# A change to a kernel

A Trainium2 kernel in Tile. Each change is traced through the code before it is run; then its result is given, and at the end why.

## The inputs

The reference program's inputs, by name, type and shape:

~~~text
L0_attn_x: float32 [32, 256, 128]
L0_attn_norm_gamma: float32 [128]
L0_attn_norm_beta: float32 [128]
L0_attn_in_w: float32 [128, 768]
L0_attn_in_b: float32 [768]
L0_attn_conv_w: float32 [256, 1, 3]
L0_attn_conv_b: float32 [256]
L0_attn_A_log: float32 [256, 64]
L0_attn_B_p: float32 [256, 64]
L0_attn_C_p: float32 [256, 64]
L0_attn_D_p: float32 [256]
L0_attn_out_w: float32 [256, 128]
L0_attn_out_b: float32 [128]
L0_ffn_gate_w: float32 [16, 128]
L0_ffn_Wg: float32 [16, 256, 128]
L0_ffn_Wu: float32 [16, 256, 128]
L0_ffn_Wd: float32 [16, 128, 256]
L0_ffn_Ws_g: float32 [256, 128]
L0_ffn_Ws_u: float32 [256, 128]
L0_ffn_Ws_d: float32 [128, 256]
L1_attn_qkv_w: float32 [128, 384]
L1_attn_qkv_b: float32 [384]
L1_attn_gate_w: float32 [128, 128]
L1_attn_gate_b: float32 [128]
L1_attn_ln_g: float32 [128]
L1_attn_ln_b: float32 [128]
L1_ffn_gate_w: float32 [128, 8]
L1_ffn_gate_b: float32 [8]
L1_ffn_w1: float32 [8, 128, 512]
L1_ffn_b1: float32 [8, 512]
L1_ffn_w2: float32 [8, 512, 128]
L1_ffn_b2: float32 [8, 128]
L1_ffn_ws1: float32 [128, 512]
L1_ffn_bs1: float32 [512]
L1_ffn_ws2: float32 [512, 128]
L1_ffn_bs2: float32 [128]
L2_attn_W_dq: float32 [128, 32]
L2_attn_W_uq: float32 [32, 128]
L2_attn_W_dkv: float32 [128, 32]
L2_attn_W_uk: float32 [32, 128]
L2_attn_W_uv: float32 [32, 128]
L2_attn_W_o: float32 [128, 128]
L2_ffn_base_W: float32 [128, 128]
L2_ffn_base_b: float32 [128]
L2_ffn_shared_A: float32 [16, 128]
L2_ffn_shared_B: float32 [128, 16]
L2_ffn_routed_A: float32 [6, 16, 128]
L2_ffn_routed_B: float32 [6, 128, 16]
L2_ffn_router_W: float32 [6, 128]
L2_ffn_router_b: float32 [6]
L3_attn_W_in: float32 [128, 128]
L3_attn_b_in: float32 [128]
L3_attn_W_out: float32 [128, 128]
L3_attn_b_out: float32 [128]
L3_attn_decay: float32 []
L3_attn_mix: float32 []
L3_ffn_in_proj_w: float32 [384, 128]
L3_ffn_in_proj_b: float32 [384]
L3_ffn_out_proj_w: float32 [128, 128]
L3_ffn_out_proj_b: float32 [128]
L3_ffn_ln1_g: float32 [128]
L3_ffn_ln1_b: float32 [128]
L3_ffn_ln2_g: float32 [128]
L3_ffn_ln2_b: float32 [128]
L3_ffn_w_group: float32 [128, 4]
L3_ffn_b_group: float32 [4]
L3_ffn_w_expert: float32 [4, 128, 2]
L3_ffn_b_expert: float32 [4, 2]
L3_ffn_w1: float32 [8, 128, 256]
L3_ffn_b1: float32 [8, 256]
L3_ffn_w2: float32 [8, 256, 128]
L3_ffn_b2: float32 [8, 128]
~~~

## The kernel

This version passes the check below. Parts that the changes do not touch are left out, as marked.

~~~python
import itertools
from contextlib import ExitStack
import numpy as np
import concourse.bass as bass
import concourse.tile as tile
from concourse import mybir
from concourse.masks import make_identity
F32 = mybir.dt.float32
BF16 = mybir.dt.bfloat16
F32R = mybir.dt.float32r
AF = mybir.ActivationFunctionType
ALU = mybir.AluOpType
AX = mybir.AxisListType
PSUM = bass.MemoryType.PSUM
DRAM = bass.MemoryType.DRAM
P = 128
NB, SEQ, D = 32, 256, 128
NT = NB * SEQ // P
NBLK = NT // 4
LN_EPS = 1e-5
NEG = -1e30
class Ctx:
    def __init__(self, tc, ins, es):
        self.tc, self.nc, self.ins = tc, tc.nc, ins
        nc = self.nc
        self.cp = es.enter_context(tc.tile_pool(name="persist", bufs=1))
        cp = self.cp
        self.x = cp.tile([P, NT, D], F32, name="x_sb")
        self.ident = cp.tile([P, P], F32, name="ident")
        make_identity(nc, self.ident)
        self.ones = cp.tile([1, P], F32, name="ones_row")
        nc.gpsimd.memset(self.ones, 1.0)
    def pool(self, es, name, bufs=1, space=None):
        kw = {} if space is None else {"space": space}
        return es.enter_context(self.tc.tile_pool(name=name, bufs=bufs, **kw))
    def load(self, pool, name, src=None, shape=None, eng=None):
        src = self.ins[name] if src is None else src
        t = pool.tile(list(shape or src.shape), F32, name=f"w_{name}")
        (eng or self.nc.sync).dma_start(t, src)
        return t
    def load_bcast(self, pool, name, n):
        t = pool.tile([P, n], F32, name=f"b_{name}")
        self.nc.sync.dma_start(t, self.ins[name].partition_broadcast(P))
        return t
    def rsqrt(self, pool, v, tag):
        nc = self.nc
        shape = list(v.shape)
        r = pool.tile(shape, F32, name=f"r_{tag}")
        t = pool.tile(shape, F32, name=f"t_{tag}")
        nc.scalar.activation(t, v, AF.Sqrt)
        nc.vector.reciprocal(r, t)
        nc.vector.tensor_mul(t, r, r)
        nc.vector.tensor_mul(t, t, v)
        nc.vector.tensor_scalar(t, t, -0.5, 1.5, ALU.mult, ALU.add)
        nc.vector.tensor_mul(r, r, t)
        return r
    def ln_stats(self, pool, src, tag, double=False):
        nc = self.nc
        st = pool.tile([P, NT, 6], F32, name=f"st_{tag}")
        for j in range(NT):
            nc.vector.bn_stats(st[:, j, :], src[:, j, :])
        mean = pool.tile([P, NT], F32, name=f"mean_{tag}")
        dif = pool.tile([P, NT], F32, name=f"dif_{tag}")
        m2 = pool.tile([P, NT], F32, name=f"m2_{tag}")
# ... lines 65 to 70 left out
        ve = pool.tile([P, NT], F32, name=f"ve_{tag}")
# ... lines 72 to 75 left out
        v2 = pool.tile([P, NT], F32, name=f"v2_{tag}")
# ... lines 77 to 81 left out
        return mean, r, r2
    def normed(self, out, j, mean, r, src=None):
        src = self.x if src is None else src
        self.nc.vector.tensor_scalar(
            out, src[:, j, :], mean[:, j : j + 1], r[:, j : j + 1], ALU.subtract, ALU.mult
        )
    def transpose4(self, ps, xn):
        for i in range(4):
            self.nc.tensor.transpose(ps[:, i * P : (i + 1) * P], xn[:, i, :], self.ident)
    def block_rows(self, pool, name, n):
        nc = self.nc
        m = pool.tile([P, n], F32, name=name)
        nc.vector.tensor_reduce(
            m, self.ident.rearrange("p (n k) -> p n k", n=n), axis=AX.X, op=ALU.add
        )
        return m
    def softmax(self, pool, out, lg):
        nc = self.nc
        n, k = lg.shape[1:]
        m = pool.tile([P, n], F32, name=f"sm_{n}")
        nc.vector.tensor_reduce(m, lg, axis=AX.X, op=ALU.max)
        nc.vector.tensor_sub(out, lg, m.unsqueeze(2).to_broadcast([P, n, k]))
        nc.scalar.activation(out, out, AF.Exp)
        nc.vector.tensor_reduce(m, out, axis=AX.X, op=ALU.add)
        nc.vector.reciprocal(m, m)
        nc.vector.tensor_mul(out, out, m.unsqueeze(2).to_broadcast([P, n, k]))
    def causal(self, pool, name="tri"):
        nc = self.nc
        m = pool.tile([P, P], F32, name=name)
        nc.gpsimd.memset(m, 1.0)
        nc.gpsimd.affine_select(
            out=m, in_=m, pattern=[[1, P]], compare_op=ALU.is_ge, fill=0.0, base=0,
            channel_multiplier=-1,
        )
        return m
    def top(self, pool, v, count):
        nc = self.nc
        n, k = v.shape[1:]
        beat = pool.tile([P, n, k, k], F32, name=f"beat{k}")
# ... lines 121 to 128 left out
        m = pool.tile([P, n, k], F32, name=f"top{k}")
# ... lines 130 to 132 left out
    def to_channels(self, dst, pp, wk, stats, affine=None):
        nc = self.nc
        for blk in range(NBLK):
            xn = wk.tile([P, 4, D], F32, name="xn")
            for i in range(4):
                self.normed(xn[:, i, :], 4 * blk + i, *stats)
            t = pp.tile([P, 512], F32, name="t")
# ... lines 140 to 146 left out
def l0_attn(K):
    nc, ins = K.nc, K.ins
    DI, NS, KW = 256, 64, 384
    GC = 4
    with ExitStack() as es:
        sp = K.pool(es, "a0", 1)
        wk = K.pool(es, "a0w", 2)
# ... lines 154 to 157 left out
        cols = K.load(sp, "a0_cols")
        gamma, beta = cols[:, 0:1], cols[:, 1:2]
        bias_v, bias_g, d_p = cols[:, 2:4], cols[:, 4:6], cols[:, 6:8]
        hT = sp.tile([P, NB, SEQ + 2], F32, name="hT")
        u = sp.tile([P, DI, 2, NB], F32, name="u")
# ... lines 163 to 165 left out
        kpad = [dram.tile([P, KW], F32, name=f"kpad{c}") for c in range(2)]
# ... lines 167 to 174 left out
        tt = sp.tile([P, SEQ], F32, name="tt")
# ... lines 176 to 179 left out
        kk = sp.tile([P, 2, KW], F32, name="kk")
        nc.gpsimd.memset(kk, 0.0)
        def impulse(c):
            acc = kk[:, c, 0:SEQ]
            for n in range(NS):
                e = kw.tile([P, SEQ], F32, name="e")
                last = nc.scalar.activation(e, tt, AF.Exp, scale=a_t[:, c, n : n + 1])
                nc.vector.scalar_tensor_tensor(
                    acc, e, b_t[:, c, n : n + 1], acc, ALU.mult, ALU.add
                )
            k0 = kk[:, c, SEQ - 1 : SEQ]
            nc.vector.tensor_add(k0, k0, d_p[:, c : c + 1])
            nc.sync.dma_start(kpad[c], kk[:, c, :])
            return last.ins
        exps = impulse(0)
        with ExitStack() as ks:
            kp = K.pool(ks, "a0k", 1)
            cw = kp.tile([P, 3, DI], F32, name="cw")
            nc.sync.dma_start(cw, ins["a0_conv_w"].partition_broadcast(P))
            wc = sp.tile([P, 3, DI], F32, name="wc")
# ... lines 200 to 202 left out
            brow = sp.tile([4, DI], F32, name="brow")
            cwr = kp.tile([4, DI], F32, name="cwr")
            inb = kp.tile([4, DI], F32, name="inb")
# ... lines 206 to 210 left out
            valid = sp.tile([4, SEQ], F32, name="valid")
# ... lines 212 to 217 left out
        with ExitStack() as ps:
# ... lines 219 to 221 left out
            for blk in range(NBLK):
                xn = wk.tile([P, 4, D], F32, name="xn")
                x0 = wk.tile([P, 4, D], F32, name="x0")
# ... lines 225 to 227 left out
                t = pt.tile([P, 512], F32, name="t")
# ... lines 229 to 235 left out
                for b in (2 * blk, 2 * blk + 1):
                    up = pu.tile([P, 2, DI], F32, name="up")
# ... lines 238 to 252 left out
        with ExitStack() as ps:
            tp = K.pool(ps, "a0tp", 4)
            py = K.pool(ps, "a0py", 3, PSUM)
            for g in range(DI // 8):
                yp = py.tile([P, 8, 2 * NB], F32, name="yp")
                for q in range(8 // GC):
                    c0 = g * 8 + q * GC
                    tz = tp.tile([P, GC, SEQ], F32, name="tz")
# ... lines 261 to 278 left out
        with ExitStack() as ps:
# ... lines 280 to 283 left out
            for blk in range(NBLK):
                z = gw.tile([P, 2, 512], F32, name="z")
                rhs = hT[:, 2 * blk : 2 * blk + 2, 1 : SEQ + 1]
                for c in range(2):
                    yT = py.tile([P, 512], F32, name="yT")
# ... lines 289 to 293 left out
                    v = pg.tile([P, 512], F32, name="v")
                    g = pg.tile([P, 512], F32, name="g")
# ... lines 296 to 301 left out
                    sv = gw.tile([P, 512], F32, name="sv")
                    sg = gw.tile([P, 512], F32, name="sg")
# ... lines 304 to 314 left out
                o = po.tile([P, 4, D], F32, name="o")
# ... lines 316 to 326 left out
def l0_ffn(K):
    nc, ins = K.nc, K.ins
    NE, CAP, F = 16, 32, 256
    ES = NE * CAP
    with ExitStack() as es:
        sp = K.pool(es, "f0", 1)
        xn = sp.tile([P, NT, D], F32, name="xn")
        idx = sp.tile([P, 4, CAP], F32, name="idx")
        tab = sp.tile([P, 4, 2, 8, 4], F32, name="tab")
# ... lines 336 to 340 left out
        same_e = sp.tile([P, NE], F32, name="same_e")
# ... lines 342 to 344 left out
        sel_b = sp.tile([P, 8, P], F32, name="sel_b")
# ... lines 346 to 350 left out
        rep = sp.tile([64, 2, 4, CAP], F32, name="rep")
# ... lines 352 to 356 left out
        tok = sp.tile([P, 2], F32, name="tok")
# ... lines 358 to 361 left out
        pos = sp.tile([P, SEQ], F32, name="pos")
# ... lines 363 to 366 left out
        with ExitStack() as ts:
            xp = K.pool(ts, "f0x", 1)
            wk = K.pool(ts, "f0w", 2)
            xnT = xp.tile([P, NBLK, 512], F32, name="xnT")
            sc = xp.tile([P, 2, NB, NE], F32, name="sc")
            with ExitStack() as ps:
                pt = K.pool(ps, "f0pt", 2, PSUM)
                pl = K.pool(ps, "f0pl", 1, PSUM)
                lg = pl.tile([P, 2, NB, NE], F32, name="lg")
                for blk in range(NBLK):
                    for j in range(4 * blk, 4 * blk + 4):
                        K.normed(xn[:, j, :], j, mean, r)
                    t = pt.tile([P, 512], F32, name="t")
# ... lines 380 to 392 left out
            def choose(q):
                t = pt.tile([P, SEQ], F32, name="st")
# ... lines 395 to 399 left out
                s = wk.tile([P, SEQ], F32, name="s")
                nc.vector.tensor_copy(s, t)
                vi = wk.tile([P, 2, CAP], F32, name="vi")
                iu = wk.tile([P, CAP], mybir.dt.uint32, name="iu")
                for k in range(CAP // 8):
# ... lines 405 to 407 left out
                    if k < CAP // 8 - 1:
                        nxt = wk.tile([P, SEQ], F32, name="s")
# ... lines 410 to 413 left out
                vt = pt.tile([64, P], F32, name="vt")
                nc.tensor.transpose(vt, vi.rearrange("p k s -> p (k s)"), K.ident)
                vs = wk.tile([64, P], F32, name="vs")
                nc.vector.tensor_copy(vs, vt)
                o = pt.tile([P, 2, P], F32, name="st")
# ... lines 419 to 423 left out
                own = wk.tile([P, 64, 4], F32, name="own")
# ... lines 425 to 431 left out
            def shared(blk):
                h = wk.tile([P, 2, 512], F32, name="h")
                for c in range(2):
                    g = pg.tile([P, 512], F32, name="g")
                    u = pg.tile([P, 512], F32, name="u")
# ... lines 437 to 441 left out
                o = po.tile([P, 4, D], F32, name="o")
# ... lines 443 to 454 left out
        xs = K.pool(es, "f0s", 1).tile([P, 4, NB, 4, CAP], F32, name="xs")
        ew = K.pool(es, "f0e", 3)
        def expert(e):
            return (
                K.load(ew, "f0_wg", ins["f0_wg"][e]),
                K.load(ew, "f0_wu", ins["f0_wu"][e]),
                K.load(ew, "f0_wd", ins["f0_wd"][e].rearrange("(c p) d -> p c d", p=P), [P, 2, D]),
            )
        experts = [expert(0), expert(1)]
        with ExitStack() as ps:
# ... lines 465 to 467 left out
            for q in range(4):
                bd = gw.tile([P, NE, CAP], F32, name="bd")
# ... lines 470 to 473 left out
                for b8 in range(8):
                    b = 8 * q + b8
                    ib = pi.tile([P, ES], F32, name="ib")
# ... lines 477 to 480 left out
                    xg = px.tile([P, ES], F32, name="xg")
                    for h in range(2):
                        pick = gw.tile([P, ES], F32, name=f"pick{h}")
# ... lines 484 to 493 left out
        with ExitStack() as ps:
# ... lines 495 to 497 left out
            for e in range(NE):
# ... lines 499 to 501 left out
                for hb in range(2):
                    xe = xs[:, e // 4, 16 * hb : 16 * hb + 16, e % 4, :]
                    h = hw.tile([P, 2, 512], F32, name="h")
                    for c in range(2):
                        g = pg.tile([P, 512], F32, name="g")
                        u = pg.tile([P, 512], F32, name="u")
# ... lines 508 to 512 left out
                    o = po.tile([P, 512], F32, name="o")
# ... lines 514 to 516 left out
        with ExitStack() as ps:
# ... lines 518 to 520 left out
            for b in range(NB):
                t = pt.tile([P, 4, D], F32, name="t")
                eo = bw.tile([P, 4, D], F32, name="eo")
                put = bw.tile([P, 4, SEQ], F32, name="put")
# ... lines 525 to 533 left out
                o = po.tile([P, 2, D], F32, name="o")
# ... lines 535 to 542 left out
def l1_attn(K):
    nc, ins = K.nc, K.ins
    with ExitStack() as es:
        sp = K.pool(es, "a1", 1)
        wk = K.pool(es, "a1w", 3)
        w = K.load(sp, "a1_w")
        wq, wkk, wv, wg = (w[:, i * D : (i + 1) * D] for i in range(4))
        bv = K.load(sp, "a1_bv")
        cols = K.load(sp, "a1_cols")
        bq, bk, bg, gamma, beta = (cols[:, i : i + 1] for i in range(5))
        mean, _, r2 = K.ln_stats(sp, K.x, "a1", double=True)
        xnT = sp.tile([P, NBLK, 512], F32, name="xnT")
        kg = sp.tile([P, NBLK, 512], F32, name="kg")
        tri = K.causal(sp)
        mask = sp.tile([P, 3, P], F32, name="mask")
# ... lines 558 to 560 left out
        vs = [sp.tile([P, 4, D + 1], F32, name=f"v{i}") for i in range(2)]
        for v in vs:
            nc.gpsimd.memset(v[:, :, D : D + 1], 1.0)
        with ExitStack() as ps:
# ... lines 565 to 567 left out
            for blk in range(NBLK):
                gp = pk.tile([P, 512], F32, name="gp")
                kp = pk.tile([P, 512], F32, name="kp")
                nc.tensor.matmul(gp, wg, xnT[:, blk, :], start=True, stop=True)
                nc.tensor.matmul(kp, wkk, xnT[:, blk, :], start=True, stop=True)
                sg = wk.tile([P, 512], F32, name="sg")
                nc.scalar.activation(sg, gp, AF.Sigmoid, bias=bg)
                nc.vector.scalar_tensor_tensor(kg[:, blk, :], kp, bk, sg, ALU.add, ALU.mult)
        with ExitStack() as ps:
# ... lines 577 to 580 left out
            for blk in range(NBLK):
                qp = pq.tile([P, 512], F32, name="qp")
                nc.tensor.matmul(qp, wq, xnT[:, blk, :], start=True, stop=True)
                q = wk.tile([P, 512], F32, name="q")
                k = wk.tile([P, 512], F32, name="k")
                qr = wk.tile([P, 512], F32, name="qr")
# ... lines 587 to 594 left out
                vp = pv.tile([P, 4, D], F32, name="vp")
# ... lines 596 to 604 left out
                for b in range(2):
                    c = b * SEQ
                    at = pa.tile([P, 3, P], F32, name="at")
# ... lines 608 to 614 left out
                    a = wk.tile([P, 3, P], F32, name="a")
                    nc.vector.tensor_mul(a, at, mask)
                    o = po.tile([P, 2, D + 1], F32, name="o")
# ... lines 618 to 623 left out
                    den = wk.tile([P, 2], F32, name="den")
# ... lines 625 to 631 left out
def l1_ffn(K):
    nc, ins = K.nc, K.ins
    NE, F = 8, 512
    FC = F // P
    with ExitStack() as es:
        sp = K.pool(es, "f1", 1)
        ew = K.pool(es, "f1e", 2)
        def expert(e):
            return (
                K.load(ew, "f1_w1", ins["f1_w1"][e]),
                K.load(ew, "f1_w2", ins["f1_w2"][e].rearrange("(c p) d -> p c d", p=P), [P, FC, D]),
            )
# ... lines 644 to 649 left out
        xnT = sp.tile([P, NBLK, 512], F32, name="xnT")
        cmb = sp.tile([P, NT, NE + 1], F32, name="cmb")
        cmbT = sp.tile([NE + 1, NBLK, 512], F32, name="cmbT")
        nc.gpsimd.memset(cmb, 1.0)
        with ExitStack() as ps:
# ... lines 655 to 659 left out
            lp = pl.tile([P, NT, NE], F32, name="lp")
# ... lines 661 to 668 left out
            lg = cp.tile([P, NT, NE], F32, name="lg")
            nc.scalar.copy(lg, lp)
            top = K.top(cp, lg, 2)
            m = cp.tile([P, NT], F32, name="m")
# ... lines 673 to 681 left out
            for blk in range(NBLK):
                t = pp.tile([NE + 1, 512], F32, name="ct")
# ... lines 684 to 689 left out
        for e in range(NE + 1):
# ... lines 691 to 693 left out
            for blk in range(NBLK):
                h = hw.tile([P, FC, 512], F32, name="h")
                for c in range(FC):
                    hp = ph.tile([P, 512], F32, name="hp")
# ... lines 698 to 700 left out
                    nc.scalar.activation(
                        h[:, c, :], hp, AF.Gelu, bias=b1[:, e * FC + c : e * FC + c + 1]
                    )
                o = po.tile([P, 4, D], F32, name="o")
                for i in range(4):
                    for c in range(FC):
                        nc.tensor.matmul(
                            o[:, i, :], h[:, c, i * P : (i + 1) * P], w2[:, c, :],
                            start=c == 0, stop=c == FC - 1 and e < NE,
                        )
                    if e == NE:
                        nc.tensor.matmul(
                            o[:, i, :], cmbT[:, blk, i * P : (i + 1) * P], b2,
                            start=False, stop=True,
                        )
                if e == NE:
# ... lines 717 to 725 left out
HEADS, HD = 16, 8
PAIRS = HEADS // 2
ONE = HD
LEAD = 12
RING = 4
TOP = 48
def attention(K, es, tag, rows, wq, wk, wv, qb, kb, bv, wo, bo, dst, causal):
    nc = K.nc
    sp = K.pool(es, tag + "s", 1)
    xp = K.pool(es, tag + "x", 2)
    hp = K.pool(es, tag + "h", 2)
    wp = K.pool(es, tag + "w", 2)
    ep = K.pool(es, tag + "e", 8)
    dp = K.pool(es, tag + "d", 3, DRAM)
    ps = K.pool(es, tag + "ps", 2, PSUM)
# ... lines 741 to 743 left out
    val = [sp.tile([P, 2, HEADS, 32], F32, name=f"val{i}") for i in range(RING)]
# ... lines 745 to 747 left out
    keys = [sp.tile([P, PAIRS, SEQ], F32R, name=f"k{i}") for i in range(RING)]
    qs = [sp.tile([P, PAIRS, SEQ], F32R, name=f"q{i}") for i in range(RING)]
    for k, q in zip(keys, qs):
        nc.gpsimd.memset(k.bitcast(F32), 1.0)
        nc.gpsimd.memset(q.bitcast(F32), 0.0)
    nh = 3 if causal else 4
    used = nh * P
    spans = [(0, P), (P, used)] if causal else [(0, SEQ), (SEQ, used)]
    hide = {}
    if causal:
        eye = sp.tile([P, P], BF16, name="eye")
        nc.vector.tensor_copy(eye, K.ident)
        for name, sign in (("q", 1), ("k", -1)):
            hide[name] = sp.tile([P, 2, P], BF16, name=f"hide{name}")
            nc.gpsimd.memset(hide[name], 0.0)
            nc.gpsimd.affine_select(
                out=hide[name], in_=hide[name], pattern=[[0, 2], [-sign, P]],
                compare_op=ALU.is_ge, fill=NEG, base=0, channel_multiplier=sign,
            )
    def cover(t, name):
        nc.tensor.matmul(
            t.rearrange("p (n q) -> p n q", n=3)[:, 0:3:2, :], eye, hide[name],
            start=False, stop=True,
        )
    xT_of, tops, exps, out_of, on_of, oT_of = {}, {}, {}, {}, {}, {}
    def turn(b):
        x = rows(b)
        t = pm.tile([P, SEQ], F32, name="m")
        for h in range(2):
            nc.tensor.transpose(t[:, h * P : (h + 1) * P], x[:, h, :], K.ident)
        xT_of[b] = xp.tile([P, SEQ], F32, name="xT")
        nc.scalar.copy(xT_of[b], t)
    def project(b):
        t = pm.tile([P, 2, SEQ], F32, name="m")
        for i, w in enumerate((wq, wk)):
            nc.tensor.matmul(t[:, i, :], w, xT_of[b], start=True, stop=True)
        for i, (bias, to) in enumerate(((qb, qs[b % RING]), (kb, keys[b % RING]))):
            half = [hp.tile([P, SEQ], F32R, name=f"half{n}") for n in range(2)]
            hi, lo = half
            if bias is None:
                nc.scalar.copy(hi, t[:, i, :])
                nc.vector.tensor_sub(lo, t[:, i, :], hi.bitcast(F32))
            else:
                nc.scalar.activation(hi, t[:, i, :], AF.Identity, bias=bias)
                nc.vector.scalar_tensor_tensor(
                    lo, t[:, i, :], bias, hi.bitcast(F32), ALU.add, ALU.subtract
                )
            d = dp.tile([2, 2, P, SEQ], F32, name=f"d{i}")
            for n in range(2):
                nc.sync.dma_start(
                    (d[n] if i == 0 else d[:, n]).rearrange("r p s -> p r s"),
                    half[n].bitcast(F32).unsqueeze(1).to_broadcast([P, 2, SEQ]),
                )
            d = d.rearrange("m n (c j p) s -> j (m n c) p s", j=2, p=PAIRS)
            for j in range(2):
                nc.sync.dma_start(to[64 * j : 64 * j + 4 * HD].bitcast(F32), d[j])
    def contents(b):
        xT = xT_of.pop(b)
        t = pm.tile([P, 2, P], F32, name="m")
        if bv is not None:
            nc.tensor.matmul(
                t, K.ones, bv.unsqueeze(1).to_broadcast([1, 2, P]), start=True, stop=False
            )
        for h in range(2):
            nc.tensor.matmul(
                t[:, h, :], xT[:, h * P : (h + 1) * P], wv,
                start=bv is None, stop=bv is None or h == 1,
            )
        nc.scalar.copy(val[b % RING][:, :, :, 0:HD], t.rearrange("p h (n c) -> p h n c", c=HD))
    def highs(b, p, j):
        q, k = qs[b % RING], keys[b % RING]
        if j == 1:
            out_of["s"] = ps.tile([P, 2, 512], F32, name="s")
        s = out_of["s"]
        r = slice(64 * j, 64 * j + TOP)
        for h, (lo, hi) in enumerate(spans):
            nc.tensor.matmul(
                s[:, j, lo:hi], q[r, p, h * P : (h + 1) * P], k[r, p, 0 : hi - lo],
                start=h == 0, stop=not causal and h == 1,
            )
            yield
        if causal:
            cover(s[:, j, 0:used], "q")
        yield
    def maxima(b, p):
        if p == 0:
            tops[b] = wp.tile([P, 3 if causal else 2, 2, PAIRS], F32, name="top")
        n = 3 if causal else 2
        nc.vector.tensor_reduce(
            tops[b][:, :, :, p].rearrange("q h j -> q j h"),
            out_of["s"][:, :, 0:used].rearrange("q j (h k) -> q j h k", h=n), axis=AX.X,
            op=ALU.max, negate=True,
        )
    def lower(b):
        top = tops.pop(b)
        if causal:
            nc.vector.tensor_tensor(top[:, 1], top[:, 1], top[:, 2], ALU.min)
        cut = wp.tile([P, 2, 2, HEADS], F32, name="cut")
        high = wp.tile([P, 2, HEADS], F32R, name="high")
        top = top[:, 0:2].rearrange("q h j p -> q h (j p)")
        nc.vector.tensor_copy(high, top)
        nc.vector.tensor_copy(cut[:, :, 0, :], high.bitcast(F32))
        nc.vector.tensor_sub(cut[:, :, 1, :], top, high.bitcast(F32))
        t = pm.tile([2 * HEADS, 2, P], F32, name="m")
        for h in range(2):
            nc.tensor.transpose(
                t[:, h, :], cut[:, h].rearrange("q i n -> q (i n)"), K.ident
            )
        row = wp.tile([2 * HEADS, SEQ], F32R, name="row")
        nc.vector.tensor_copy(row, t.rearrange("n h q -> n (h q)"))
        for i in range(2):
            for j in range(2):
                r = i * HEADS + j * PAIRS
                at = 64 * j + TOP + i
                nc.sync.dma_start(
                    qs[b % RING][at : at + 1].bitcast(F32), row[r : r + PAIRS].bitcast(F32)
                )
    def weights(b, p, j):
        q, k = qs[b % RING], keys[b % RING]
        r = slice(64 * j, 64 * j + 64)
        t = pt.tile([P, used], F32, name="t")
        for kh in range(2):
            late = kh * P if causal else 0
            nc.tensor.matmul(
                t[:, kh * SEQ : kh * SEQ + SEQ - late], k[r, p, kh * P : (kh + 1) * P],
                q[r, p, late:SEQ], start=kh == 0, stop=not causal and kh == 1,
            )
            yield
        if causal:
            cover(t, "k")
        e = exps[2 * p + j] = ep.tile([P, used], F32, name="e")
        nc.scalar.activation(e, t, AF.Exp)
        yield
    def values(b, g, kh):
        if kh == 0 and g == 0:
            out_of[b] = xp.tile([P, 4, SEQ], F32, name="out")
        if kh == 0 and g % 2 == 0:
            out_of[b, 0] = pa.tile([P, 2, SEQ], F32, name="o")
        o = out_of[b, 0][:, g % 2]
        late = kh * P if causal else 0
        for i in range(4):
            nc.tensor.matmul(
                o[32 * i : 32 * i + 32, late:SEQ], val[b % RING][:, kh, 4 * g + i, :],
                exps[4 * g + i][:, kh * SEQ : kh * SEQ + SEQ - late],
                start=kh == 0, stop=kh == 1, tile_position=(0, 32 * i),
            )
        if kh and g % 2:
            nc.scalar.copy(out_of[b][:, g - 1 : g + 1, :], out_of.pop((b, 0)))
    def heads(b, h):
        t = pm.tile([P, 4, P], F32, name="m")
        for g in range(4):
            nc.tensor.transpose(t[:, g, :], out_of[b][:, g, h * P : (h + 1) * P], K.ident)
        t = t.rearrange("p g (i c) -> p (g i) c", c=32)
        rec = wp.tile([P, HEADS], F32, name="rec")
        on = on_of[b, h] = wp.tile([P, HEADS, HD], F32, name="on")
        nc.vector.reciprocal(rec, t[:, :, ONE])
        nc.vector.tensor_mul(on, t[:, :, 0:HD], rec.unsqueeze(2).to_broadcast([P, HEADS, HD]))
    def back(b, h):
        if h == 0:
            oT_of[b] = wp.tile([P, SEQ], F32, name="oT")
        else:
            out_of.pop(b)
        t = pm.tile([P, P], F32, name="m")
        nc.tensor.transpose(t, on_of.pop((b, h)).rearrange("p n c -> p (n c)"), K.ident)
        nc.scalar.copy(oT_of[b][:, h * P : (h + 1) * P], t)
    def join(b):
        oT = oT_of.pop(b)
        t = pm.tile([P, 2, P], F32, name="m")
        if bo is not None:
            nc.tensor.matmul(
                t, K.ones, bo.unsqueeze(1).to_broadcast([1, 2, P]), start=True, stop=False
            )
        for h in range(2):
            nc.tensor.matmul(
                t[:, h, :], oT[:, h * P : (h + 1) * P], wo,
                start=bo is None, stop=bo is None or h == 1,
            )
        y = dst[:, 2 * b : 2 * b + 2, :]
        nc.vector.tensor_add(y, y, t)
    total = NB * PAIRS
    def step(t):
        b, p = t // PAIRS, t % PAIRS
        now = 0 <= t < total
        a = t + LEAD
        for j in range(2):
            both = [weights(b, p, j)] if now else []
            if a < total:
                both.append(highs(a // PAIRS, a % PAIRS, 1 - j))
            for _ in itertools.zip_longest(*both):
                pass
        if a < total:
            maxima(a // PAIRS, a % PAIRS)
        v = t - 2
        if 0 <= v < total:
            values(v // PAIRS, v % PAIRS // 2, v % 2)
        ahead, known = b + RING - 1, (a - 1) // PAIRS
        fetch = RING <= ahead < NB
        before = 1 <= b <= NB
        if p == 0 and fetch:
            turn(ahead)
        if p == 1 and fetch:
            project(ahead)
        if p == 2 and before:
            heads(b - 1, 0)
        if p == 3 and before:
            back(b - 1, 0)
        if p == 3 and fetch:
            contents(ahead)
        if a % PAIRS == 0 and 0 <= known < NB:
            lower(known)
        if p == 5 and before:
            heads(b - 1, 1)
        if p == 6 and before:
            back(b - 1, 1)
        if p == 7 and before:
            join(b - 1)
    with K.tc.manual_schedule(engines={nc.tensor.engine, nc.scalar.engine, nc.vector.engine}):
        for b in range(RING):
# ... lines 966 to 968 left out
        for t in range(-LEAD, total + PAIRS):
            step(t)
def l2_attn(K):
    nc, ins = K.nc, K.ins
    DC = 32
    with ExitStack() as es:
        sp = K.pool(es, "a2", 1)
        xw = K.pool(es, "a2x", 2)
        wo = K.load(sp, "a2_wo")
        w = sp.tile([P, 3, P], F32, name="wqkv")
        mean, r = K.ln_stats(sp, K.x, "a2")
        with ExitStack() as ps:
            wp = K.pool(ps, "a2w", 1)
            pp = K.pool(ps, "a2p", 1, PSUM)
            up = K.load(wp, "a2_up")
            down = K.load(wp, "a2_down", ins["a2_down"].rearrange("n r d -> r n d"), [DC, 2, D])
            t = pp.tile([P, 3, P], F32, name="t")
            for n, i in ((0, 0), (1, 1), (2, 1)):
                nc.tensor.matmul(
                    t[:, n, :], down[:, i, :], up[:, n * P : (n + 1) * P], start=True, stop=True
                )
            nc.vector.tensor_scalar_mul(w[:, 0, :], t[:, 0, :], HD**-0.5)
            nc.vector.tensor_copy(w[:, 1:3, :], t[:, 1:3, :])
        def rows(b):
            xn = xw.tile([P, 2, D], F32, name="xn")
            for i in range(2):
                j = 2 * b + i
                nc.gpsimd.tensor_scalar(
                    xn[:, i, :], K.x[:, j, :], mean[:, j : j + 1], r[:, j : j + 1],
                    ALU.subtract, ALU.mult,
                )
            return xn
        attention(
            K, es, "a2", rows, w[:, 0, :], w[:, 1, :], w[:, 2, :], None, None, None, wo, None,
            K.x, True,
        )
def l2_ffn(K):
    nc, ins = K.nc, K.ins
    NE, R = 6, 16
    NR = R * (NE + 1)
    with ExitStack() as es:
        sp = K.pool(es, "f2", 1)
        wk = K.pool(es, "f2w", 3)
        base = K.load(sp, "f2_base")
        down = K.load(sp, "f2_down")
        up = K.load(sp, "f2_up")
# ... lines 1015 to 1017 left out
        xnT = sp.tile([P, NBLK, 512], F32, name="xnT")
        gate = sp.tile([P, NT, NE], F32, name="gate")
        with ExitStack() as ps:
# ... lines 1021 to 1023 left out
            lg = pl.tile([P, NT, NE], F32, name="lg")
            nc.tensor.matmul(
                lg, K.ones, rb.unsqueeze(1).to_broadcast([1, NT, NE]), start=True, stop=False
            )
            for j in range(NT):
                nc.tensor.matmul(
                    lg[:, j, :], xnT[:, j // 4, j % 4 * P : (j % 4 + 1) * P], rw,
                    start=False, stop=j == NT - 1,
                )
            K.softmax(sp, gate, lg)
        top = K.top(sp, gate, 2)
        nc.vector.tensor_mul(gate, gate, top)
        den = sp.tile([P, NT], F32, name="den")
        nc.vector.tensor_reduce(den, gate, axis=AX.X, op=ALU.add)
        nc.vector.tensor_scalar_add(den, den, 1e-6)
        nc.vector.reciprocal(den, den)
        nc.vector.tensor_mul(gate, gate, den.unsqueeze(2).to_broadcast([P, NT, NE]))
        hs = [sp.tile([P, 4, NR + 1], F32, name=f"h{i}") for i in range(2)]
        for h in hs:
            nc.gpsimd.memset(h[:, :, NR : NR + 1], 1.0)
        with ExitStack() as ps:
# ... lines 1045 to 1047 left out
            for blk in range(NBLK):
                hp = ph.tile([P, 4, NR], F32, name="hp")
# ... lines 1050 to 1060 left out
                t = pp.tile([NR + 1, 512], F32, name="t")
                for i in range(4):
                    nc.tensor.transpose(t[:, i * P : (i + 1) * P], h[:, i, :], K.ident)
                hT = wk.tile([NR + 1, 512], F32, name="hT")
                nc.scalar.copy(hT, t)
                o = po.tile([P, 4, D], F32, name="o")
# ... lines 1067 to 1072 left out
def l3_attn(K):
    nc, ins = K.nc, K.ins
    with ExitStack() as es:
        sp = K.pool(es, "a3", 1)
        wk = K.pool(es, "a3w", 3)
# ... lines 1078 to 1083 left out
        w_now = sp.tile([P, D], F32, name="w_now")
        w_old = sp.tile([P, D], F32, name="w_old")
        rest = sp.tile([P, 1], F32, name="rest")
# ... lines 1087 to 1089 left out
        decay = sp.tile([P, SEQ], F32, name="decay")
        nc.vector.tensor_copy(decay, dm[:, 0:1].to_broadcast([P, SEQ]))
        xnT = [sp.tile([P, 2, SEQ + 1], F32, name=f"xnT{i}") for i in range(3)]
# ... lines 1093 to 1097 left out
        for blk in range(NBLK):
            xn = wk.tile([P, 4, D], F32, name="xn")
            for i in range(4):
                K.normed(xn[:, i, :], 4 * blk + i, mean, r)
            t = pp.tile([P, 512], F32, name="t")
# ... lines 1103 to 1105 left out
            hp = ph.tile([P, 512], F32, name="hp")
            nc.tensor.matmul(hp, w_now, xt[:, :, 1 : SEQ + 1], start=True, stop=False)
            nc.tensor.matmul(hp, w_old, xt[:, :, 0:SEQ], start=False, stop=True)
            h = wk.tile([P, 2, SEQ], F32, name="h")
            nc.scalar.activation(h.rearrange("p b s -> p (b s)"), hp, AF.Relu, bias=b_in)
            st = wk.tile([P, 2, SEQ], F32, name="st")
# ... lines 1112 to 1115 left out
            o = po.tile([P, 4, D], F32, name="o")
            nc.tensor.matmul(
                o, K.ones, b_out.unsqueeze(1).to_broadcast([1, 4, D]), start=True, stop=False
            )
            for i in range(4):
                nc.tensor.matmul(
                    o[:, i, :], st[:, i // 2, i % 2 * P : (i % 2 + 1) * P], w_out,
                    start=False, stop=i == 3,
                )
            xb = K.x[:, 4 * blk : 4 * blk + 4, :]
            nc.vector.tensor_add(xb, xb, o)
def l3_ffn(K):
    nc, ins = K.nc, K.ins
    NG, NE, F = 4, 8, 256
    FC = F // P
    with ExitStack() as es:
        sp = K.pool(es, "f3", 1)
        y = sp.tile([P, NT, D], F32, name="y")
        def channels(pp):
            for blk in range(NBLK):
                t = pp.tile([P, 512], F32, name="t")
                K.transpose4(t, y[:, 4 * blk : 4 * blk + 4, :])
                nc.scalar.copy(xnT[:, blk, :], t)
        with ExitStack() as ps:
            wp = K.pool(ps, "f3w", 1)
            mean, r = K.ln_stats(wp, K.x, "f3")
            def rows(b):
                for j in (2 * b, 2 * b + 1):
                    nc.gpsimd.tensor_scalar(
                        y[:, j, :], K.x[:, j, :], mean[:, j : j + 1], r[:, j : j + 1],
                        ALU.subtract, ALU.mult,
                    )
                return y[:, 2 * b : 2 * b + 2, :]
            qkv = K.load(wp, "f3_qkv")
            wq, wk, wv = qkv[:, 0:P], qkv[:, P : 2 * P], qkv[:, 2 * P :]
            wo = K.load(wp, "f3_wo")
            cols = K.load(wp, "f3_cols")
            bv, bo = K.load(wp, "f3_bv"), K.load(wp, "f3_bo")
            qb, kb = cols[:, 0:1], cols[:, 1:2]
            nc.vector.tensor_scalar_mul(wq, wq, HD**-0.5)
            nc.vector.tensor_scalar_mul(qb, qb, HD**-0.5)
            attention(K, ps, "f3", rows, wq, wk, wv, qb, kb, bv, wo, bo, y, False)
        sp = K.pool(es, "f3m", 1)
        xnT = sp.tile([P, NBLK, 512], F32, name="xnT")
        ew = K.pool(es, "f3e", 2)
        def expert(e):
            return (
                K.load(ew, "f3_w1", ins["f3_w1"][e]),
                K.load(ew, "f3_w2", ins["f3_w2"][e].rearrange("(c p) d -> p c d", p=P), [P, FC, D]),
            )
# ... lines 1166 to 1171 left out
        def affine(t, i):
            n = t.shape[1]
            nc.gpsimd.tensor_mul(t, t, ln[:, i : i + 1, :].to_broadcast([P, n, D]))
            nc.gpsimd.tensor_add(t, t, ln[:, i + 1 : i + 2, :].to_broadcast([P, n, D]))
        cmb = sp.tile([P, NT, NE], F32, name="cmb")
        with ExitStack() as ps:
# ... lines 1178 to 1187 left out
            bank = pl.tile([P, 2, 512], F32, name="ge")
            ge = bank[:, :, 0 : n * (NG + NE)].rearrange("p h (n e) -> p h n e", n=n)
            for h in range(2):
                nc.tensor.matmul(
                    ge[:, h], K.ones, gate_b.unsqueeze(1).to_broadcast([1, n, NG + NE]),
                    start=True, stop=False,
                )
                for j in range(n):
                    t = h * n + j
                    nc.tensor.matmul(
                        ge[:, h, j, :], xnT[:, t // 4, t % 4 * P : (t % 4 + 1) * P], gate_w,
                        start=False, stop=j == n - 1,
                    )
            lg = gp.tile([P, NT, NG], F32, name="lg")
            le = gp.tile([P, NT, NE], F32, name="le")
# ... lines 1203 to 1216 left out
            for blk in range(NBLK):
                t = pp.tile([NE, 512], F32, name="ct")
                for i in range(4):
                    nc.tensor.transpose(t[:, i * P : (i + 1) * P], cmb[:, 4 * blk + i, :], K.ident)
                cT = cw.tile([NE, 512], F32, name="cT")
                nc.scalar.copy(cT, t)
                o = po.tile([P, 4, D], F32, name="o")
# ... lines 1224 to 1229 left out
        with ExitStack() as ps:
# ... lines 1231 to 1233 left out
            for e in range(NE):
# ... lines 1235 to 1237 left out
                for blk in range(NBLK):
                    h = hw.tile([P, FC, 512], F32, name="h")
                    for c in range(FC):
                        hp = ph.tile([P, 512], F32, name="hp")
# ... lines 1242 to 1247 left out
                    o = po.tile([P, 4, D], F32, name="o")
# ... lines 1249 to 1268 left out
STAGES = [l0_attn, l0_ffn, l1_attn, l1_ffn, l2_attn, l2_ffn, l3_attn, l3_ffn]
def build(tc, ins, out, stages=None):
    with ExitStack() as es:
        K = Ctx(tc, ins, es)
# ... lines 1273 to 1280 left out
        dst = out.rearrange("(j p) d -> p j d", p=P)
# ... lines 1282 to 1285 left out
def layout(i):
    def col(*vs):
        return np.ascontiguousarray(
            np.concatenate([np.asarray(v).reshape(-1, P).T for v in vs], axis=1)
        )
    def row(v):
        return np.asarray(v).reshape(1, -1)
    L = {"x": np.asarray(i["L0_attn_x"]).reshape(NB * SEQ, D)}
# ... lines 1294 to 1297 left out
    L["a0_conv_w"] = a["conv_w"][:, 0, :].T
    L["a0_conv_b"] = row(a["conv_b"])
    L["a0_A"], L["a0_B"], L["a0_C"] = a["A_log"], a["B_p"], a["C_p"]
    L["a0_out_w"], L["a0_out_b"] = a["out_w"], row(a["out_b"])
    a = {k[7:]: np.asarray(v) for k, v in i.items() if k.startswith("L0_ffn_")}
    L["f0_gate_w"] = a["gate_w"].T
# ... lines 1304 to 1307 left out
    L["a1_w"] = np.concatenate([a["qkv_w"], a["gate_w"]], axis=1)
    L["a1_cols"] = col(a["qkv_b"][:256], a["gate_b"], a["ln_g"], a["ln_b"])
    L["a1_bv"] = row(a["qkv_b"][256:])
    a = {k[7:]: np.asarray(v) for k, v in i.items() if k.startswith("L1_ffn_")}
    L["f1_gate_w"], L["f1_gate_b"] = a["gate_w"], row(a["gate_b"])
    L["f1_w1"] = np.concatenate([a["w1"], a["ws1"][None]])
    L["f1_w2"] = np.concatenate([a["w2"], a["ws2"][None]])
    L["f1_b1"] = col(a["b1"], a["bs1"])
    L["f1_b2"] = np.concatenate([a["b2"], row(a["bs2"])])
    def paired(w):
        w = np.asarray(w)
        w = w.reshape(w.shape[0], PAIRS, 2, HD).transpose(0, 3, 2, 1)
        return w.reshape(w.shape[0], HEADS * HD)
    a = {k[8:]: np.asarray(v) for k, v in i.items() if k.startswith("L2_attn_")}
    L["a2_down"] = np.stack([a["W_dq"].T, a["W_dkv"].T])
    L["a2_up"] = np.concatenate([paired(a["W_uq"]), paired(a["W_uk"]), a["W_uv"]], axis=1)
    L["a2_wo"] = a["W_o"]
    a = {k[7:]: np.asarray(v) for k, v in i.items() if k.startswith("L2_ffn_")}
    L["f2_base"] = a["base_W"].T
    L["f2_down"] = np.concatenate([a["shared_A"], a["routed_A"].reshape(-1, D)]).T
    L["f2_up"] = np.concatenate(
        [a["shared_B"].T, a["routed_B"].transpose(0, 2, 1).reshape(-1, D), row(a["base_b"])]
    )
    L["f2_router_w"], L["f2_router_b"] = a["router_W"].T, row(a["router_b"])
    a = {k[8:]: np.asarray(v) for k, v in i.items() if k.startswith("L3_attn_")}
    L["a3_w_in"], L["a3_w_out"] = a["W_in"].T, a["W_out"].T
    L["a3_b_in"], L["a3_b_out"] = col(a["b_in"]), row(a["b_out"])
    L["a3_dm"] = row(np.stack([a["decay"], a["mix"]]))
    a = {k[7:]: np.asarray(v) for k, v in i.items() if k.startswith("L3_ffn_")}
    w, b = a["in_proj_w"].T, row(a["in_proj_b"])
    L["f3_qkv"] = np.concatenate(
        [paired(w[:, :D]), paired(w[:, D : 2 * D]), w[:, 2 * D :]], axis=1
    )
    L["f3_cols"] = col(paired(b[:, :D]), paired(b[:, D : 2 * D]))
    L["f3_bv"], L["f3_wo"], L["f3_bo"] = b[:, 2 * D :], a["out_proj_w"].T, row(a["out_proj_b"])
    L["f3_ln"] = row(np.stack([a["ln1_g"], a["ln1_b"], a["ln2_g"], a["ln2_b"]]))
    L["f3_gate_w"] = np.concatenate(
        [a["w_group"], a["w_expert"].transpose(1, 0, 2).reshape(D, -1)], axis=1
    )
    L["f3_gate_b"] = row(np.concatenate([a["b_group"], a["b_expert"].reshape(-1)]))
    L["f3_w1"], L["f3_b1"] = a["w1"], col(a["b1"])
    L["f3_w2"], L["f3_b2"] = a["w2"], a["b2"]
    return {k: np.ascontiguousarray(v) for k, v in L.items()}
def kernel(**inputs):
    import concourse.bacc as bacc
    from concourse.bass_utils import run_bass_kernel_spmd
    nc = bacc.Bacc("TRN2", target_bir_lowering=False, num_devices=1)
    arrays = layout(inputs)
    ins = {
        n: nc.dram_tensor(f"in_{n}", a.shape, mybir.dt.from_np(a.dtype), kind="ExternalInput").ap()
        for n, a in arrays.items()
    }
    out = nc.dram_tensor("out_0", (NB * SEQ, D), F32, kind="ExternalOutput").ap()
    with tile.TileContext(nc) as tc:
        build(tc, ins, out)
    r = run_bass_kernel_spmd(nc, [{f"in_{n}": a for n, a in arrays.items()}], core_ids=[0])
    return r.results[0]["out_0"].reshape(NB, SEQ, D)
~~~

## The check

Each version is built for the chip and then run in the instruction-level simulator with its race detector on. The run must end, and the outputs must be finite and agree with the reference within bounds. A version can fail by a data race, a semaphore race, a deadlock, NaN or inf, wrong values, a read of memory that it has not written, or a refusal by the build. The simulator fills memory that was never written with NaN and refuses most reads of bytes that still belong to an earlier tile. Tile gives a tile its slot at its first write; tiles of one tag take their slots in the order in which the code first writes them, while other ready work may be reordered; a deadlock over slots is found when the kernel is built.

## Change 1, to the kernel above

~~~diff
--- before.py
+++ after.py
@@ -727,9 +727,10 @@
 PAIRS = HEADS // 2
 ONE = HD
 LEAD = 12
+FIRST = 2
 RING = 4
 TOP = 48
-def attention(K, es, tag, rows, wq, wk, wv, qb, kb, bv, wo, bo, dst, causal):
+def attention(K, es, tag, rows, wq, wk, wv, qb, kb, wo, bias, dst, causal):
     nc = K.nc
     sp = K.pool(es, tag + "s", 1)
     xp = K.pool(es, tag + "x", 2)
@@ -755,20 +756,51 @@
     spans = [(0, P), (P, used)] if causal else [(0, SEQ), (SEQ, used)]
     hide = {}
     if causal:
-        eye = sp.tile([P, P], BF16, name="eye")
-        nc.vector.tensor_copy(eye, K.ident)
-        for name, sign in (("q", 1), ("k", -1)):
-            hide[name] = sp.tile([P, 2, P], BF16, name=f"hide{name}")
-            nc.gpsimd.memset(hide[name], 0.0)
-            nc.gpsimd.affine_select(
-                out=hide[name], in_=hide[name], pattern=[[0, 2], [-sign, P]],
-                compare_op=ALU.is_ge, fill=NEG, base=0, channel_multiplier=sign,
-            )
-    def cover(t, name):
-        nc.tensor.matmul(
-            t.rearrange("p (n q) -> p n q", n=3)[:, 0:3:2, :], eye, hide[name],
-            start=False, stop=True,
-        )
+        H = P // 2
+        pick = sp.tile([P, 2, P], BF16, name="pick")
+        nc.vector.memset(pick, 0.0)
+        for j in range(2):
+            r = slice(H * j, H * j + H)
+            for n in range(2):
+                nc.vector.tensor_copy(pick[r, n, H * n : H * n + H], K.ident[r, r])
+        with ExitStack() as ts:
+            tp = K.pool(ts, tag + "t", 1)
+            for name, sign in (("q", 1), ("k", -1)):
+                m = tp.tile([P, P], F32, name=f"m{name}")
+                nc.gpsimd.memset(m, 0.0)
+                nc.gpsimd.affine_select(
+                    out=m, in_=m, pattern=[[-sign, P]], compare_op=ALU.is_ge, fill=NEG, base=0,
+                    channel_multiplier=sign,
+                )
+                hide[name] = sp.tile([P, 2, H], BF16, name=f"hide{name}")
+                for j in range(2):
+                    r = slice(H * j, H * j + H)
+                    nc.vector.tensor_copy(
+                        hide[name][r], m[r, r].unsqueeze(1).to_broadcast([H, 2, H])
+                    )
+            below = tp.tile([2, SEQ], F32, name="below")
+            late = tp.tile([2, SEQ], F32, name="late")
+            for t, keep, fill in ((below, 1.0, 0.0), (late, 0.0, NEG)):
+                nc.gpsimd.memset(t, keep)
+                nc.gpsimd.affine_select(
+                    out=t, in_=t, pattern=[[-1, SEQ]], compare_op=ALU.is_gt, fill=fill, base=H,
+                    channel_multiplier=P,
+                )
+            for k, q in zip(keys, qs):
+                for j in range(2):
+                    at = H * j + 4 * HD
+                    for to, t in ((q, below), (k, late)):
+                        nc.vector.tensor_copy(
+                            to[at : at + 2], t.unsqueeze(1).to_broadcast([2, PAIRS, SEQ])
+                        )
+    def cover(t, name, j):
+        r = slice(64 * j, 64 * j + 64)
+        for n in range(2):
+            nc.tensor.matmul(
+                t.rearrange("p (n q) -> p n q", n=3)[:, 0:3:2, 64 * n : 64 * n + 64],
+                pick[r, n, :], hide[name][r], start=False, stop=n == 1,
+            )
+            yield
     xT_of, tops, exps, out_of, on_of, oT_of = {}, {}, {}, {}, {}, {}
     def turn(b):
         x = rows(b)
@@ -777,6 +809,9 @@
             nc.tensor.transpose(t[:, h * P : (h + 1) * P], x[:, h, :], K.ident)
         xT_of[b] = xp.tile([P, SEQ], F32, name="xT")
         nc.scalar.copy(xT_of[b], t)
+        if bias is not None:
+            y = dst[:, 2 * b : 2 * b + 2, :]
+            nc.gpsimd.tensor_add(y, y, bias.unsqueeze(1).to_broadcast([P, 2, D]))
     def project(b):
         t = pm.tile([P, 2, SEQ], F32, name="m")
         for i, w in enumerate((wq, wk)):
@@ -804,14 +839,9 @@
     def contents(b):
         xT = xT_of.pop(b)
         t = pm.tile([P, 2, P], F32, name="m")
-        if bv is not None:
-            nc.tensor.matmul(
-                t, K.ones, bv.unsqueeze(1).to_broadcast([1, 2, P]), start=True, stop=False
-            )
         for h in range(2):
             nc.tensor.matmul(
-                t[:, h, :], xT[:, h * P : (h + 1) * P], wv,
-                start=bv is None, stop=bv is None or h == 1,
+                t[:, h, :], xT[:, h * P : (h + 1) * P], wv, start=True, stop=True
             )
         nc.scalar.copy(val[b % RING][:, :, :, 0:HD], t.rearrange("p h (n c) -> p h n c", c=HD))
     def highs(b, p, j):
@@ -827,8 +857,7 @@
             )
             yield
         if causal:
-            cover(s[:, j, 0:used], "q")
-        yield
+            yield from cover(s[:, j, 0:used], "q", j)
     def maxima(b, p):
         if p == 0:
             tops[b] = wp.tile([P, 3 if causal else 2, 2, PAIRS], F32, name="top")
@@ -838,16 +867,18 @@
             out_of["s"][:, :, 0:used].rearrange("q j (h k) -> q j h k", h=n), axis=AX.X,
             op=ALU.max, negate=True,
         )
-    def lower(b):
+    def halve(b):
         top = tops.pop(b)
         if causal:
             nc.vector.tensor_tensor(top[:, 1], top[:, 1], top[:, 2], ALU.min)
-        cut = wp.tile([P, 2, 2, HEADS], F32, name="cut")
+        cut = tops[b] = wp.tile([P, 2, 2, HEADS], F32, name="cut")
         high = wp.tile([P, 2, HEADS], F32R, name="high")
         top = top[:, 0:2].rearrange("q h j p -> q h (j p)")
         nc.vector.tensor_copy(high, top)
         nc.vector.tensor_copy(cut[:, :, 0, :], high.bitcast(F32))
         nc.vector.tensor_sub(cut[:, :, 1, :], top, high.bitcast(F32))
+    def lower(b):
+        cut = tops.pop(b)
         t = pm.tile([2 * HEADS, 2, P], F32, name="m")
         for h in range(2):
             nc.tensor.transpose(
@@ -874,7 +905,7 @@
             )
             yield
         if causal:
-            cover(t, "k")
+            yield from cover(t, "k", j)
         e = exps[2 * p + j] = ep.tile([P, used], F32, name="e")
         nc.scalar.activation(e, t, AF.Exp)
         yield
@@ -913,14 +944,9 @@
     def join(b):
         oT = oT_of.pop(b)
         t = pm.tile([P, 2, P], F32, name="m")
-        if bo is not None:
-            nc.tensor.matmul(
-                t, K.ones, bo.unsqueeze(1).to_broadcast([1, 2, P]), start=True, stop=False
-            )
         for h in range(2):
             nc.tensor.matmul(
-                t[:, h, :], oT[:, h * P : (h + 1) * P], wo,
-                start=bo is None, stop=bo is None or h == 1,
+                t[:, h, :], oT[:, h * P : (h + 1) * P], wo, start=True, stop=True
             )
         y = dst[:, 2 * b : 2 * b + 2, :]
         nc.vector.tensor_add(y, y, t)
@@ -940,33 +966,36 @@
         v = t - 2
         if 0 <= v < total:
             values(v // PAIRS, v % PAIRS // 2, v % 2)
-        ahead, known = b + RING - 1, (a - 1) // PAIRS
-        fetch = RING <= ahead < NB
-        before = 1 <= b <= NB
+        ahead, known = b + RING - 1, a // PAIRS - 1
+        fetch = FIRST <= ahead < NB
+        known = known if 0 <= known < NB else None
+        before = b - 1 if 1 <= b <= NB else None
+        if p == 0 and 2 <= b <= NB + 1:
+            join(b - 2)
         if p == 0 and fetch:
             turn(ahead)
         if p == 1 and fetch:
             project(ahead)
-        if p == 2 and before:
-            heads(b - 1, 0)
-        if p == 3 and before:
-            back(b - 1, 0)
-        if p == 3 and fetch:
+        if p == 3 and before is not None:
+            heads(before, 0)
+        if p == 4 and before is not None:
+            back(before, 0)
+        if p == 4 and fetch:
             contents(ahead)
-        if a % PAIRS == 0 and 0 <= known < NB:
+        if a % PAIRS == 0 and known is not None:
+            halve(known)
+        if a % PAIRS == 1 and known is not None:
             lower(known)
-        if p == 5 and before:
-            heads(b - 1, 1)
-        if p == 6 and before:
-            back(b - 1, 1)
-        if p == 7 and before:
-            join(b - 1)
+        if p == 6 and before is not None:
+            heads(before, 1)
+        if p == 7 and before is not None:
+            back(before, 1)
     with K.tc.manual_schedule(engines={nc.tensor.engine, nc.scalar.engine, nc.vector.engine}):
-        for b in range(RING):
+        for b in range(FIRST):
             turn(b)
             project(b)
             contents(b)
-        for t in range(-LEAD, total + PAIRS):
+        for t in range(-LEAD, total + PAIRS + 1):
             step(t)
 def l2_attn(K):
     nc, ins = K.nc, K.ins
@@ -999,8 +1028,7 @@
                 )
             return xn
         attention(
-            K, es, "a2", rows, w[:, 0, :], w[:, 1, :], w[:, 2, :], None, None, None, wo, None,
-            K.x, True,
+            K, es, "a2", rows, w[:, 0, :], w[:, 1, :], w[:, 2, :], None, None, wo, None, K.x, True,
         )
 def l2_ffn(K):
     nc, ins = K.nc, K.ins
@@ -1150,11 +1178,20 @@
             wq, wk, wv = qkv[:, 0:P], qkv[:, P : 2 * P], qkv[:, 2 * P :]
             wo = K.load(wp, "f3_wo")
             cols = K.load(wp, "f3_cols")
-            bv, bo = K.load(wp, "f3_bv"), K.load(wp, "f3_bo")
-            qb, kb = cols[:, 0:1], cols[:, 1:2]
+            bo = K.load(wp, "f3_bo")
+            qb, kb, bv = cols[:, 0:1], cols[:, 1:2], cols[:, 2:3]
             nc.vector.tensor_scalar_mul(wq, wq, HD**-0.5)
             nc.vector.tensor_scalar_mul(qb, qb, HD**-0.5)
-            attention(K, ps, "f3", rows, wq, wk, wv, qb, kb, bv, wo, bo, y, False)
+            bias = wp.tile([P, D], F32, name="bias")
+            with ExitStack() as bs:
+                pb = K.pool(bs, "f3pb0", 1, PSUM)
+                bvs = wp.tile([P, P], F32, name="bvs")
+                nc.vector.tensor_copy(bvs, bv.to_broadcast([P, P]))
+                t = pb.tile([P, D], F32, name="t")
+                nc.tensor.matmul(t, bvs, wo, start=True, stop=False)
+                nc.tensor.matmul(t, K.ones, bo, start=False, stop=True)
+                nc.vector.tensor_copy(bias, t)
+            attention(K, ps, "f3", rows, wq, wk, wv, qb, kb, wo, bias, y, False)
         sp = K.pool(es, "f3m", 1)
         xnT = sp.tile([P, NBLK, 512], F32, name="xnT")
         ew = K.pool(es, "f3e", 2)
@@ -1338,8 +1375,8 @@
     L["f3_qkv"] = np.concatenate(
         [paired(w[:, :D]), paired(w[:, D : 2 * D]), w[:, 2 * D :]], axis=1
     )
-    L["f3_cols"] = col(paired(b[:, :D]), paired(b[:, D : 2 * D]))
-    L["f3_bv"], L["f3_wo"], L["f3_bo"] = b[:, 2 * D :], a["out_proj_w"].T, row(a["out_proj_b"])
+    L["f3_cols"] = col(paired(b[:, :D]), paired(b[:, D : 2 * D]), b[:, 2 * D :])
+    L["f3_wo"], L["f3_bo"] = a["out_proj_w"].T, row(a["out_proj_b"])
     L["f3_ln"] = row(np.stack([a["ln1_g"], a["ln1_b"], a["ln2_g"], a["ln2_b"]]))
     L["f3_gate_w"] = np.concatenate(
         [a["w_group"], a["w_expert"].transpose(1, 0, 2).reshape(D, -1)], axis=1
~~~

### Trace

1. Hunks in order.
- `FIRST = 2`; `attention` drops `bv`, `bo`, gains `bias`.
- Causal setup: `eye` becomes `pick` [128,2,128] bf16; `hide` becomes [128,2,64]; `below`, `late` [2,256] are copied into partitions 64j+32, 64j+33 of `qs`, `keys`; pool `a2t`.
- `cover` becomes a generator of two 64-row matmuls.
- `turn` adds `bias` to `dst` on GpSimd.
- `contents`, `join` lose the ones-matmul; PSUM tag `m`, start and stop on each.
- `highs`, `weights`: `yield from cover`; `highs` loses its last `yield`.
- `lower` splits into `halve` and `lower` through `tops[b]`.
- `step` retimed; prologue 2 batches; loop one trip longer.
- `l3_ffn`: `bias` = bv·wo + bo through pool `f3pb0`; `f3_cols` gains a column.

2. Left out: the pools `pm`, `pt`, `pa` and the setup of `val` (lines 741 to 747); their depths are not assumed.

3. Causal mask. Does it still cover each diagonal block? `m` for "q" keeps p − f ≥ 0 and fills NEG where key > query. `hide[r]` takes `m[r, r]`, a 64×64 triangle, the same for both j. `pick[r, n, :]` holds the 64-identity in columns 64n..64n+63, so cover n adds the triangle to output partitions 64n.. at columns 64n.. of blocks 0 and 2, and zeros on the other partitions. The remaining quarter is query < 64, key ≥ 64 in a block. `below` row c keeps 1 where 64 + 128c − s > 0: row 0 for s < 64, row 1 for s < 192. `late` row 0 is NEG for s ≥ 64, row 1 for s ≥ 192. The product q·k gains NEG for (q<64, k≥64) and (q<192, k≥192). Pair q=10, k=100: row 0 masks. Pair q=150, k=200: row 1 masks. Pair q=150, k=100: row 0 has q=0, row 1 has k=0; sum 0, allowed. Pair q<128, k≥128 is never computed. Partitions 32, 33 lie inside both `TOP` = 48 and the 64-row slices; `project` writes 0..31 and `lower` 48, 49. The mask is equivalent.

4. Operands of the setup. `to[at : at + 2]` starts at 32 or 96, a quadrant start, from a source at partition 0, one SBUF input. The output dtype is float32r, as `high` is in `tensor_copy(high, top)`; 1.0, 0.0 stay exact and NEG stays huge. The copy into `pick[r, n, ...]` keeps partitions r on both sides. The GpSimd memsets of `k`, `q` precede these copies in code, and Tile orders the overlapping writes. The Trainium skill does not say which start partitions a two-partition VectorE write may use; this stays a small build risk.

5. PSUM banks under row tiling. The Trainium skill, "TensorE: Matmul & The Clock Gate", states that operands in distinct row groups run concurrently, and the Trainium skill, "PSUM — Partial Sum Buffer", that two row tiles writing one bank collide. `cover(t, "k", j)` uses rows 64j..64j+63, as the `weights` matmuls on `t` do. `cover(s[:, j], "q", j)` uses rows 64j.., and `highs` for that j uses 64j..64j+47; `s[:, j]` is one 2 KiB bank per j. In `step`, `weights(j)` pairs with `highs(1 - j)`, on different tiles. Each bank sees one row group only.

6. Written-bits. In `highs`, h=0 starts and writes columns 0:128; h=1 overwrites 128:384 with bits clear; both covers add on columns whose bits are set. `weights` likewise: 0:256, then 256:384. In `contents` and `join`, the second `start=True` clears bits but leaves the first half's data, and nothing accumulates afterwards.

7. Generators. Causal: `weights` yields 2+2+1, `highs` 2+2; `zip_longest` drains both, so the Exp is emitted. Non-causal `highs` yields twice and ends with both matmuls issued.

8. Retimed fetch. t from −12: b = −2 for t −12..−9 gives ahead 1, below FIRST. b = −1: `turn(2)` t=−8, `project(2)` −7, `contents(2)` −4. `highs` of batch 2 starts at a=16, t=4. Generally `project(b+3)` at t=8b+1 precedes `highs(b+3)` at 8b+12. It overwrites slot (b−1)%4, whose last `weights` ran at 8b−1. `contents(b+3)` at 8b+4 overwrites `val` of b−1, last read by `values` at t=8b+1. The last fetch is ahead=31 at b=28. Tag `xT` (2 slots): written at p=0, popped at p=4.

9. `halve` and `lower`. `maxima(0, 7)` at a=7; `halve(0)` at a=8, t=−4; `lower(0)` at t=−3; `weights(0)` at t=0. For batch k: `lower` at t=8k−3, three steps ahead of use, with Tile ordering the DMA against the matmul read. k=31: a=256, 257, known=31. At a=264 known=32 becomes None. In the `halve` step `maxima(k+1, 0)` takes the second `top` slot while k's is read; two live, two slots. `tops[b]` keys k and k+1 are distinct.

10. Tail. `values` of batch b ends at t=8b+9. `heads(b,0)` at 8b+11, `back` 8b+12, `heads(b,1)` 8b+14, `back(b,1)` 8b+15, `join(b)` 8b+16. `out` of b+1 is first written at t=8b+10+1 or later, `out` of b+2 after 8b+18, past the last read of b at 8b+14; two slots suffice. `oT` of b+1 is written at 8b+20, after `join(b)`. Last trip: t=264, b=33, `join(31)`; the range ends at 264 inclusive. Each tag-`m` tile is produced and read inside one function, so no new hold spans steps.

11. Bias in `turn`. In `l3_ffn`, `rows(b)` writes `y[:, 2b:2b+2]`, the transposes read it, then the GpSimd add rewrites it. Tile orders the add after the TensorE read and after the earlier GpSimd write, whose partitions belong to the same cores. All operands are SBUF. `turn` runs once per batch (0, 1 in the prologue, 2..31 in steps), so the bias lands once, before `join`. In `l2_attn` bias is None, matching the old two Nones.

12. Bias value. Softmax weights sum to 1, so output = A·V·wo + bv·wo + bo. `bvs[c, m]` = bv[c]; `bvs.T @ wo` gives Σ_c bv[c]·wo[c,d] on each partition; `ones.T @ bo` adds bo. `b[:, 2D:]` is unpaired, as `wv` and `on` are. `col` yields [128,3]. `f3pb0` closes before the attention pools open, so its bank returns. `bias` is written before its first read.

13. Space. `l3_ffn` gains 1 KiB per partition (`bias`, `bvs`) and drops `f3_bv`; `l2_attn` gains 3 KiB for `a2t` while `pick` and `hide` total 1 KiB against 1.25 KiB before. The total cannot be formed from printed lines.

14. Weighing. No step found a certain fault. Residual risks in order: a build refusal over the float32r copy at partitions 32/96 or space; a bank conflict from the 64-row covers. The riskiest new access is that cover, closed by `r = slice(64 * j, 64 * j + 64)` matching its bank's row group. The forecast is a pass.

Verdict before the run: it passes the check (chance of passing: 77 in 100).

### Result

The version passed the check. It also gave the right result on a Trainium2 chip.

## Why change 1 passed

A near version failed with a data race:

~~~text
PsumBankConflict: PSUM bank conflict (core 0): PE WRITE(s_12129) and the earlier PE WRITE(s_12129) both use PSUM bank 1, partitions 0-31, and nothing orders them: the earlier instruction is PE instruction #5688 and engine PE is only synchronized with PE instructions through #5682. PSUM collision: two Tensor Engine matmuls from different row tiles (stationary operands at SBUF partitions 64 and 0, tiling mode 64x128) write the same PSUM bank quadrant (partitions 0-127 and 0-127) without ordering. The PE array runs different row tiles of one tiling mode concurrently; on trn2 this is NRT error 1004 (PSUM_COLLISION) at 4 or more fp32 columns per matmul and silently wrong sums at 1-2 columns.
[cut]
~~~

From that version to this one:

~~~diff
--- before.py
+++ after.py
@@ -757,19 +757,47 @@
     hide = {}
     if causal:
-        eye = sp.tile([P, P], BF16, name="eye")
-        nc.vector.tensor_copy(eye, K.ident)
-        for name, sign in (("q", 1), ("k", -1)):
-            hide[name] = sp.tile([P, 2, P], BF16, name=f"hide{name}")
-            nc.gpsimd.memset(hide[name], 0.0)
-            nc.gpsimd.affine_select(
-                out=hide[name], in_=hide[name], pattern=[[0, 2], [-sign, P]],
-                compare_op=ALU.is_ge, fill=NEG, base=0, channel_multiplier=sign,
-            )
+        H = P // 2
+        pick = sp.tile([P, 2, P], BF16, name="pick")
+        nc.vector.memset(pick, 0.0)
+        for j in range(2):
+            r = slice(H * j, H * j + H)
+            for n in range(2):
+                nc.vector.tensor_copy(pick[r, n, H * n : H * n + H], K.ident[r, r])
+        with ExitStack() as ts:
+            tp = K.pool(ts, tag + "t", 1)
+            for name, sign in (("q", 1), ("k", -1)):
+                m = tp.tile([P, P], F32, name=f"m{name}")
+                nc.gpsimd.memset(m, 0.0)
+                nc.gpsimd.affine_select(
+                    out=m, in_=m, pattern=[[-sign, P]], compare_op=ALU.is_ge, fill=NEG, base=0,
+                    channel_multiplier=sign,
+                )
+                hide[name] = sp.tile([P, 2, H], BF16, name=f"hide{name}")
+                for j in range(2):
+                    r = slice(H * j, H * j + H)
+                    nc.vector.tensor_copy(
+                        hide[name][r], m[r, r].unsqueeze(1).to_broadcast([H, 2, H])
+                    )
+            below = tp.tile([2, SEQ], F32, name="below")
+            late = tp.tile([2, SEQ], F32, name="late")
+            for t, keep, fill in ((below, 1.0, 0.0), (late, 0.0, NEG)):
+                nc.gpsimd.memset(t, keep)
+                nc.gpsimd.affine_select(
+                    out=t, in_=t, pattern=[[-1, SEQ]], compare_op=ALU.is_gt, fill=fill, base=H,
+                    channel_multiplier=P,
+                )
+            for k, q in zip(keys, qs):
+                for j in range(2):
+                    at = H * j + 4 * HD
+                    for to, t in ((q, below), (k, late)):
+                        nc.vector.tensor_copy(
+                            to[at : at + 2], t.unsqueeze(1).to_broadcast([2, PAIRS, SEQ])
+                        )
     def cover(t, name, j):
-        for n in (j, 1 - j):
-            r = slice(64 * n, 64 * n + 64)
+        r = slice(64 * j, 64 * j + 64)
+        for n in range(2):
             nc.tensor.matmul(
-                t.rearrange("p (n q) -> p n q", n=3)[:, 0:3:2, :], eye[r], hide[name][r],
-                start=False, stop=n != j,
+                t.rearrange("p (n q) -> p n q", n=3)[:, 0:3:2, 64 * n : 64 * n + 64],
+                pick[r, n, :], hide[name][r], start=False, stop=n == 1,
             )
             yield
~~~

The weak place is the two-matmul `cover`. The rule comes from the message and from the Trainium skill, "PSUM — Partial Sum Buffer": TensorE runs different row tiles of one tiling mode concurrently, so they must not write one bank quadrant unordered.

The near version looped `for n in (j, 1 - j)` with `r = slice(64 * n, 64 * n + 64)`. `eye[r]` came from partition 0 in one matmul and partition 64 in the other, both writing all 128 partitions of `s[:, j]`. That matches the message: `s_12129` twice, stationary operands at partitions 64 and 0, mode 64x128. One of the pair is the `1 - j` cover, the only writer of that bank from the other row tile; the message does not tell whether the other is the `j` cover or a score matmul of `highs`. At 256 columns for a cover and 128 or 256 for a score matmul, the message gives error 1004 on a chip (not run).

Here `r = slice(64 * j, 64 * j + 64)` stands outside the loop, so both covers use the row tile of their score matmuls. With 64 rows, `pick[r, n, :]` reaches only the two diagonal 64×64 triangles. The remaining quarter is masked in the score product by `below` and `late` at `H * j + 4 * HD`. The kernel before the change avoided the conflict with one 128-row `eye` matmul.

The trace in hindsight. The forecast was right. Step 5 decided it, and step 14 named the closing line, `r = slice(64 * j, 64 * j + 64)`. Step 5's "one row group only" holds per tile; reuse of a `pt` slot by the other `j` rests on the left-out pool lines, and step 12's sum to 1 rests on the left-out ones column of `val`. The build and the chip run settle the doubts of steps 4 and 13: the two-partition float32r copies at partitions 32 and 96 are accepted, and the space fits.

To carry over. When a 128-row matmul into PSUM is split into 64-row matmuls, list the start partition of the stationary operand for every matmul that writes that bank. Matmuls of one tiling mode writing one bank quadrant without a wait or an explicit drain between them must share the row tile.
